# A change to a kernel

A Trainium2 kernel in raw Bass. Each change is traced through the code before it is run; then its result is given, and at the end why.

## The inputs

The reference program's inputs, by name, type and shape:

~~~text
x: float32 [2, 1024, 256]
ctx_1024: float32 [2, 77, 256]
g_xattn: float32 [2]
g_ffn: float32 [2]
L0_xattn_Wq: float32 [256, 256]
L0_xattn_Wk: float32 [256, 256]
L0_xattn_Wv: float32 [256, 256]
L0_xattn_lambda_q1: float32 [8]
L0_xattn_lambda_q2: float32 [8]
L0_xattn_lambda_k1: float32 [8]
L0_xattn_lambda_k2: float32 [8]
L0_ffn_W1: float32 [256, 64]
L0_ffn_b1: float32 [64]
L0_ffn_W2: float32 [64, 8]
L0_ffn_b2: float32 [8]
L0_ffn_Wa: float32 [8, 256, 1024]
L0_ffn_Wb: float32 [8, 1024, 256]
L1_xattn_Wq: float32 [256, 256]
L1_xattn_bq: float32 [256]
L1_xattn_Wo: float32 [256, 256]
L1_xattn_bo: float32 [256]
L1_ffn_w_gate: int32 [768, 256]
L1_ffn_w_up: int32 [768, 256]
L1_ffn_w_down: int32 [256, 768]
~~~

## The kernel

This version passes the check below. Parts that the changes do not touch are left out, as marked.

~~~python
from contextlib import ExitStack
import concourse.bass as bass
from concourse import mybir
F32 = mybir.dt.float32
F32R = mybir.dt.float32r
I32 = mybir.dt.int32
U32 = mybir.dt.uint32
ALU = mybir.AluOpType
ACT = mybir.ActivationFunctionType
AX_X = mybir.AxisListType.X
P = 128
B, T, D, S = 2, 1024, 256, 77
NT = 512
J = B * T // NT
TT = NT // P
KC = D // P
G = D // 32
HEADS = (32, 16)
NS = tuple(h // G for h in HEADS)
DV = 16
SCALE = (8 ** -0.5, 16 ** -0.5)
LAMBDA_INIT = 0.8
EPS = 1e-5
NZ, TOPK, RH, FF = 8, 3, 64, 1024
FC = FF // P
Z = B * TOPK
HID = 768
HC = HID // P
DEQ = 1.0 / 127.0
ATT0, FFN0, ATT1, FFN1 = range(4)
SMALL = 13
LAG = 2
ROWS = 96
WIDE = 64
def weave(main, side):
    out = []
    for n, step in enumerate(main):
        out.append(step)
        out += side.get(n, [])
    return out
def spread(side, steps, first, last):
    for i, s in enumerate(steps):
        side.setdefault(first + i * (last - first) // len(steps), []).append(s)
def attention_tile(a, j, side, filler, first, last, left):
    out, gaps = [], []
    def gap(u):
        if first <= u < last:
            gaps.append(len(out))
    for u in range(HEADS[a] // 2):
        out.append(("attend", a, j, u))
        gap(u)
        if u % 2:
            if left:
                done = left.pop(0)
                out.append(("values",) + done)
                gap(u)
                out.append(("outputs",) + done)
                if done[2] % 2:
                    out.append(("mix", a, done[1], done[2] // 2))
                gap(u)
            left.append((a, j, u // 2))
        out += side.get(u, [])
    at = {}
    if filler:
        for i, step in enumerate(filler):
            at.setdefault(gaps[i * len(gaps) // len(filler)], []).append(step)
    whole = list(at.get(0, []))
    for i, step in enumerate(out):
        whole.append(step)
        whole += at.get(i + 1, [])
    return whole
def attention_end(left):
    out = []
    while left:
        done = left.pop(0)
        out += [("values",) + done, ("outputs",) + done]
        if done[2] % 2:
            out.append(("mix", done[0], done[1], done[2] // 2))
    return out
def plan():
    def units(a):
        return 8 if a == 0 else 4
    def half_maxima(a, j, c):
        half = units(a) // 2
        return [("max", a, j, t, c * half + u) for t in range(TT) for u in range(half)] + [("negmax", a, j, c)]
    def maxima(a, j):
        return half_maxima(a, j, 0) + half_maxima(a, j, 1)
    def norm(stage, j):
        return [("stats", stage, j, t) for t in range(TT)] + [("norm", stage, j)]
    def norm_in(side, at, stage, j, gap, turn_gap):
        for i, step in enumerate(norm(stage, j)):
            side.setdefault(at + i // 2, []).append(step)
        side.setdefault(at + 2 + gap, []).append(("scale", stage, j))
        side.setdefault(at + 2 + gap + turn_gap, []).append(("turn", stage, j))
    def keys(a, first, last):
        return [("keys", a, i) for i in range(first, last)]
    def moves(a, j):
        return [("q_move", a, j, c) for c in range(KC)]
    steps = norm(ATT0, 0) + [("weights_split", 0), ("scale", ATT0, 0), ("turn", ATT0, 0), ("weights_split", 1),
                             ("query", 0, 0)] + moves(0, 0)
    steps += keys(0, 0, 5) + [("heads", 0)]
    steps += weave(half_maxima(0, 0, 0), {2: norm(ATT0, 1), 5: [("scale", ATT0, 1)], 8: [("turn", ATT0, 1)],
                                          11: [("query", 0, 1)] + moves(0, 1)})
    steps += [("coefficients",)]
    left = []
    for j in range(J):
        side = {}
        filler = maxima(0, j + 1) if j + 1 < J else []
        if j == 0:
            filler = half_maxima(0, 0, 1) + filler
# ... lines 111 to 114 left out
        if j + 2 < J:
            norm_in(side, 0, ATT0, j + 2, 2, 2)
            side.setdefault(8, []).append(("query", 0, j + 2))
            side.setdefault(9, []).append(("q_move", 0, j + 2, 0))
            side.setdefault(15, []).append(("q_move", 0, j + 2, 1))
        if j:
            norm_in(side, 8, FFN0, j - 1, 2, 2)
            side.setdefault(13, []).append(("residual", j - 1))
        if j == 2:
            side.setdefault(14, []).extend([("route", 0), ("zone_load", 0)])
# ... lines 125 to 127 left out
        steps += attention_tile(0, j, side, filler, 0, 14 if j else 16, left)
    steps += attention_end(left)
    steps += [("zone_load2", 0), ("heads", 1), ("zone_load", 1), ("zone_load2", 1)]
    side = {}
# ... lines 132 to 142 left out
    side.setdefault(12, []).append(("route", 1))
# ... lines 144 to 147 left out
    b1 = per * TOPK
# ... lines 149 to 152 left out
    spread(side, maxima(1, 0), b1 + 14, b1 + 27)
    spread(side, maxima(1, 1), b1 + 27, b1 + 43)
# ... lines 155 to 159 left out
    for j in range(J):
        side = {}
# ... lines 162 to 168 left out
        if j == 1:
# ... lines 170 to 174 left out
            side.setdefault(7, []).append(("q_move", 1, 3, 1))
        if j == 2:
            side.setdefault(6, []).append(("ffn_split", 2))
        filler = maxima(1, j + 1) if 0 < j < J - 1 else []
        if j:
            side.setdefault(7, []).extend([("turn_mix", j - 1), ("project", j - 1)])
        if j > 1:
            norm_in(side, 0, FFN1, j - 2, 1, 2)
        steps += attention_tile(1, j, side, filler, 1, 8, left)
    steps += attention_end(left)
    steps += norm(FFN1, 2)
    side = {0: [("scale", FFN1, 2)], 1: [("turn", FFN1, 2)], 3: [("turn_mix", 3)], 5: [("project", 3)],
            6: norm(FFN1, 3), 8: [("scale", FFN1, 3)], 10: [("turn", FFN1, 3)]}
# ... lines 188 to 193 left out
def slots_of(step):
    kind = step[0]
    n = {"turn": KC, "query": KC, "max": 1, "negmax": 1, "route": 2, "out": 2, "turn_mix": KC,
         "project": 2, "keys": 1}.get(kind, 0)
    return [step + (i,) for i in range(n)]
def flamingo(nc, x, ctx_t, g_x, g_f, wq0, wk0, wv0, lq1, lq2, lk1, lk2, w1, b1, w2, b2, wa, wb,
             wq1, bq, bq_c, bq_g, wo, bo, wg, wu, wd, ident_in, pick_in, out):
    PLAN = plan()
    order, aux, seen = {}, {}, {}
    home, uses, turn_now, banks, lent = {}, [0, 0, 0], 0, 3, []
    for step in PLAN:
        order[step] = seen.get(step[0], 0)
        seen[step[0]] = order[step] + 1
        if step[0] in ("zone", "gated"):
# ... lines 208 to 210 left out
        for key in slots_of(step):
# ... lines 212 to 218 left out
    before = {key for step in PLAN[:first_zone] for key in slots_of(step)}
    LENT = [[key for key in lent if key in before], [key for key in lent if key not in before]]
    ctx = ExitStack()
    with ctx:
        top = [16512]
        def at(name, shape, dt, offset):
            return nc.alloc_sbuf_tensor_at(name, shape, dt, offset=offset)
        def place(name, shape, dt):
            n = 4
            for s in shape[1:]:
                n *= s
            t = at(name, shape, dt, top[0])
            top[0] += -(-n // 32) * 32
            return t
        X = place("X", [P, J * TT, D], F32)
        XN = place("XN", [P, TT, D], F32)
        XH = place("XH", [P, J, KC, NT], F32R)
        XL = place("XL", [P, J, KC, NT], F32R)
        QH = place("QH", [P, KC, NT], F32R)
        QL = place("QL", [P, KC, NT], F32R)
        QG = [place(f"QG{i}", [P, G, NT], F32R) for i in range(2)]
# ... lines 240 to 243 left out
        KALL = [KA0, KA1]
        KA = [k[:, 0:B * h * S].rearrange("p (b h n) -> p b h n", b=B, h=h) for k, h in zip(KALL, HEADS)]
        KT1 = place("KT1", [P, G, B * S], F32R)
        V = [place(f"V{a}", [P, B, D // DV, DV + 1], F32) for a in range(2)]
        p_at = top[0]
        PB = [place(f"PB{i}", [P, 2, NT], F32) for i in range(2)]
        o_at = top[0]
        O = [place(f"O{i}", [P, 8, TT, 32], F32) for i in range(2)]
        MIX = place("MIX", [P, TT, D], F32)
        YS = place("YS", [P, KC, NT], F32)
# ... lines 254 to 258 left out
        NM = place("NM", [P, 2, TT, HEADS[0]], F32)
        NMT = place("NMT", [32 + HEADS[0] // 2, NT], F32R)
        ident = place("ident", [P, P], F32)
        pick = place("pick", [P, sum(NS)], F32)
        BOG = place("BOG", [P, D], F32)
        CF = place("CF", [P, HEADS[0]], F32)
        TG = place("TG", [P, 5], F32)
        GIN = place("GIN", [P, 4], F32)
        LAM2 = place("LAM2", [P, 6], F32)
        BQC = place("BQC", [P, KC], F32)
        BQD = place("BQD", [P, G], F32)
        ST = place("ST", [P, TT, 6], F32)
        MV = place("MV", [P, TT, 2], F32)
        RSTD = place("RSTD", [P, 4, TT], F32)
        AB = place("AB", [P, 2, TT], F32)
        NHALF = place("NHALF", [P, TT], F32)
        RZ = place("RZ", [P, 2, 8, TT], F32)
        POOLED = place("POOLED", [P, KC, J], F32)
        RHID = place("RHID", [RH, 2], F32)
        W1 = place("W1", [P, KC, RH], F32)
        W2 = place("W2", [RH, NZ], F32)
        B1 = place("B1", [RH, 1], F32)
        B2 = place("B2", [P, NZ], F32)
        RT = place("RT", [P, 6, 8], F32)
        RI = place("RI", [P, B, 8], U32)
        WK = place("WK", [P, B, TOPK], F32)
        big = top[0]
        WSA = place("WSA", [P, KC, FF], F32)
        WSB = place("WSB", [P, FC, D], F32)
        split_at = top[0]
        WAH = place("WAH", [P, KC, FF], F32R)
        WAL = place("WAL", [P, KC, FF], F32R)
        WBH = place("WBH", [P, FC, D], F32R)
        WBL = place("WBL", [P, FC, D], F32R)
# ... lines 293 to 296 left out
        WDH = place("WDH", [P, KC, G, 3, 32], F32R)
        WDL = place("WDL", [P, KC, G, 3, 32], F32R)
        WVH = place("WVH", [P, KC, D], F32R)
        WVL = place("WVL", [P, KC, D], F32R)
        CH = place("CH", [P, KC, B * S], F32R)
        CL = place("CL", [P, KC, B * S], F32R)
        CR = place("CR", [P, KC, B * S], F32)
        WOR = place("WOR", [P, KC, D], F32)
        assert top[0] <= pb3_at, top[0]
        top[0] = big
        WKR = place("WKR", [P, KC, D], F32)
        WVR = place("WVR", [P, KC, D], F32)
        WQR = place("WQR", [P, KC, D], F32)
        WQ1R = place("WQ1R", [P, KC, D], F32)
        BQR = place("BQR", [P, D], F32)
        BOR = place("BOR", [P, D], F32)
        LAM = place("LAM", [P, 4, 8], F32)
        pb_at = split_at - 8 * NT
        assert top[0] <= pb_at
        KT = [KT0, KT1]
# ... lines 317 to 319 left out
        WOH = at("WOH", [P, KC, D], F32R, wq_at)
        WOL = at("WOL", [P, KC, D], F32R, wq_at + 2048)
        HH = [at(f"HH{i}", [P, NT], F32R, p_at + 2048 * i) for i in range(2)]
        HL = [at(f"HL{i}", [P, NT], F32R, p_at + 4096 + 2048 * i) for i in range(2)]
        HF = [at(f"HF{i}", [P, NT], F32, ka_at + 4 * (B * HEADS[1] * S + WIDE) + 2048 * i) for i in range(2)]
        SG = [at(f"SG{i}", [P, NT], F32, qg1_at + 2048 * i) for i in range(2)]
        top[0] = big
        WI = [place(f"WI{i}", [P, KC * HID], I32) for i in range(2)]
        WGH = place("WGH", [P, KC, HID], F32R)
        WGL = place("WGL", [P, KC, HID], F32R)
        WUH = place("WUH", [P, KC, HID], F32R)
        WUL = place("WUL", [P, KC, HID], F32R)
        WNH = place("WNH", [P, HC, D], F32R)
        WNL = place("WNL", [P, HC, D], F32R)
        assert top[0] <= 229368, top[0]
        SC = ctx.enter_context(nc.psum_tensor("SC", [P, 2, 2, NT], F32))
        PV = ctx.enter_context(nc.psum_tensor("PV", [P, 2, NT], F32))
        AUX = ctx.enter_context(nc.psum_tensor("AUX", [P, 2, NT], F32))
        def sem(name):
            return ctx.enter_context(nc.semaphore(name))
# ... lines 340 to 343 left out
        q_moved = [[sem(f"q_moved{i}{c}") for c in range(KC)] for i in range(2)]
# ... lines 345 to 348 left out
        split_hi, split_done, split1_done = sem("split_hi"), sem("split_done"), sem("split1_done")
# ... lines 350 to 352 left out
        pool_set, keys_hi, ka_ready = sem("pool_set"), sem("keys_hi"), sem("ka_ready")
        stats_done = sem("stats_done")
        var_ready, rstd_ready, xn_ready = sem("var_ready"), sem("rstd_ready"), sem("xn_ready")
        hi_ready, qh_ready = sem("hi_ready"), sem("qh_ready")
# ... lines 357 to 364 left out
        qg_set = sem("qg_set")
        dve_step, pool_step = sem("dve_step"), sem("pool_step")
        added = sem("added")
        def filled(eng, key):
            eng.wait_ge(aux_ready, aux[key] + 1)
        def used(eng, key):
            eng.wait_ge(aux_free[home[key][0]], home[key][1] + 1)
        def bank(key):
            n = home[key][0]
            return AUX[:, n, :] if n < 2 else PV[:, 1, :]
        def frees(key):
            return aux_free[home[key][0]]
        units = [HEADS[a] // 2 for a in range(2)]
        def unit(a, j, u):
            return (J * units[0] if a else 0) + units[a] * j + u
        def probs(n):
            return PB[n % 4] if n % 4 < 2 else PB2[0 if n < A0_UNITS else 1][n % 4 - 2]
        def oct_of(a, j, o):
            return unit(a, j, 0) // 4 + o
        A0_UNITS, ALL_UNITS = unit(1, 0, 0), unit(1, J, 0)
        PER = 2 * FC
        ZSTEPS, GSTEPS = PER * Z, HC * J
        NORMS = [s for s in PLAN if s[0] == "norm"]
        OUTS = [s for s in PLAN if s[0] == "out"]
        EVACS = [s for s in PLAN if s[0] == "evac"]
        def zone_end_of(j):
            return PER * (TOPK * (j // 2) + TOPK - 1) + FC * (j % 2 + 1)
        block = ctx.enter_context(nc.Block())
        @block.sync
        def _(sp):
            def chunks(ap):
                return ap.rearrange("(c p) n -> p c n", p=P)
# ... lines 397 to 403 left out
            sp.dma_start(WOR[:, :, :], chunks(wo)).then_inc(wo_in, 16)
            sp.dma_start(W1[:, :, :], chunks(w1)).then_inc(wo_in, 16)
            for step in PLAN:
                kind = step[0]
                if kind == "q_move":
                    _, a, j, c = step
                    n = J * a + j
                    if n >= 2:
                        sp.wait_ge(sc_ready, unit((n - 2) // J, (n - 2) % J, 0) + units[(n - 2) // J] * (c + 1) // KC)
                    used(sp, ("query", a, j, c))
                    for r in range(4):
                        for q, src in enumerate((QH, QL, QH)):
                            sp.dma_start(QG[n % 2][32 * q:32 * q + 32, 4 * c + r, :].bitcast(F32),
                                         src[32 * r:32 * r + 32, c, :].bitcast(F32)).then_inc(q_moved[n % 2][c], 16)
                elif kind == "negmax":
                    _, a, j, c = step
                    n = J * a + j
                    used(sp, step + (0,))
                    if n < 2:
                        sp.wait_ge(qg_set, n + 1)
                    for g in range(G // KC):
                        at_g = 32 * c + NS[a] * g
                        sp.dma_start(QG[n % 2][ROWS:ROWS + NS[a], G // KC * c + g, :].bitcast(F32),
                                     NMT[at_g:at_g + NS[a], :].bitcast(F32)).then_inc(m_moved[n % 2][c], 16)
                elif kind == "zone_load":
                    z = step[1]
                    sp.wait_ge(r_done, z // TOPK + 1)
                    if z:
                        sp.wait_ge(zsplit_done, FC * z)
                    else:
                        used(sp, ("keys", 1, 4, 0))
# ... lines 435 to 460 left out
        def _(pool):
            def spread_row(ap):
                return ap.rearrange("(a n) -> a n", a=1).to_broadcast([P, ap.shape[0]])
# ... lines 464 to 472 left out
            def lo_part(dst, raw, hi):
                return pool.tensor_tensor(dst, raw, hi.bitcast(F32), ALU.subtract)
            pool.memset(NHALF[:, :], -0.5).then_inc(pool_set, 1)
            for v in V:
                pool.memset(v[:, :, :, DV:DV + 1], 1.0).then_inc(pool_set, 1)
            pool.wait_ge(pool_set, 3)
            for i, kt in enumerate(KT):
                if i:
                    pool.wait_ge(pool_set, 3 + i)
                pool.memset(kt[ROWS:P, :, :].bitcast(F32), 1.0).then_inc(pool_set, 1)
            pool.wait_ge(pool_set, 5)
            chain = 0
            for step in PLAN:
                kind = step[0]
                if kind == "norm":
# ... lines 488 to 491 left out
                    pool.wait_ge(pool_step, chain)
                    pool.tensor_tensor(RSTD[:, 3, :], RSTD[:, 2, :], RSTD[:, 1, :], ALU.mult).then_inc(rstd_ready, 1)
                elif kind == "residual":
                    j = step[1]
# ... lines 496 to 552 left out
        def _(act):
            copy, ident_f = ACT.Copy, ACT.Identity
            def dup_hi(raw):
                act.activation(WDH[:, :, :, :, :].rearrange("p c g q r -> p (c g) q r"),
                               raw[:, :, :].rearrange("p c (g r) -> p (c g) r", r=32).unsqueeze(2)
                               .to_broadcast([P, KC * G, 3, 32]), copy).then_inc(split_hi, 1)
            for dst, src in ((ident, ident_in), (pick, pick_in)):
                act.dma_start(dst[:, :], src).then_inc(const_in, 16)
            def gated_hi(s):
                act.wait_ge(hf_ready, s + 1)
                if s >= 2:
                    act.wait_ge(gy_done, s - 1)
                act.activation(HH[s % 2][:, :], HF[s % 2][:, :], copy).then_inc(ghh_ready, 1)
            for step in PLAN:
# ... lines 567 to 570 left out
                elif kind == "weights_split" and step[1] == 2:
                    act.wait_ge(wq1_in, 16)
                    act.activation(WQ1H[:, :, :], WQ1R[:, :, :], copy).then_inc(split_hi, 1)
                    filled(act, ("keys", 0, 4, 0))
                    dup_hi(WQ1R)
                elif kind == "weights_split":
                    act.wait_ge(kv_in, 48)
                    act.activation(CH[:, :, :], CR[:, :, :], copy).then_inc(split_hi, 1)
                    dup_hi(WKR)
                    act.activation(WVH[:, :, :], WVR[:, :, :], copy).then_inc(split_hi, 1)
                elif kind == "turn":
                    _, stage, j = step
# ... lines 583 to 634 left out
                elif kind == "attend":
# ... lines 636 to 642 left out
                    if a == 1 and n < A0_UNITS + 4:
                        act.wait_ge(y_done, ZSTEPS)
                    act.activation(probs(n)[0:S, :, :], SC[0:S, n % 2, :, :], ACT.Exp, scale=SCALE[a]).then_inc(exp_done, 1)
                elif kind == "wo_split":
                    act.wait_ge(wo_in, 32)
                    filled(act, ("query", 0, J - 1, KC - 1))
                    act.activation(WOH[:, :, :], WOR[:, :, :], copy).then_inc(wo_hi, 1)
                elif kind == "route":
# ... lines 651 to 653 left out
                    act.activation(RHID[:, b:b + 1], bank(key)[0:RH, 0:1], ACT.Tanh, bias=B1[:, :],
                                   scale=1.0 / T).then_inc(frees(key), 1)
                    act.wait_ge(r_max, b + 1)
                    act.activation(RT[:, 3, :], RT[:, 0, :], ACT.Exp, bias=RT[:, 2, 0:1],
                                   accum_out=RT[:, 2, 1:2]).then_inc(r_exp, 1)
                elif kind == "zone_split":
# ... lines 660 to 665 left out
                    else:
                        filled(act, ("keys", 1, 4, 0))
                        act.wait_ge(ka_ready, 1)
                        act.wait_ge(wo_done, 1)
                    act.activation(WAH[:, :, P * f:P * (f + 1)], WSA[:, :, P * f:P * (f + 1)], copy).then_inc(zsplit_hi, 1)
                    act.activation(WBH[:, f, :], WSB[:, f, :], copy,
                                   scale=WK[:, z // TOPK, z % TOPK:z % TOPK + 1]).then_inc(zsplit_hi, 1)
                elif kind == "zone":
                    s = step[1]
# ... lines 675 to 706 left out
                elif kind == "gated":
# ... lines 708 to 711 left out
                    else:
                        act.wait_ge(sc_ready, ALL_UNITS)
                    act.activation(SG[s % 2][:, :], SC[:, s % 2, 0, :], ACT.Silu, scale=DEQ).then_inc(silu_done, 1)
                    if s:
                        gated_hi(s - 1)
# ... lines 717 to 719 left out
        def _(dve):
            chain = [0]
            dve.memset(PV[:, :, :], 0.0).then_inc(pv_set, 1)
            for qg in QG:
                dve.memset(qg[ROWS:P, :, :].bitcast(F32), 0.0).then_inc(qg_set, 1)
            def link(ins):
                chain[0] += 1
                ins.then_inc(dve_step, 1)
                dve.wait_ge(dve_step, chain[0])
            def lo_part(dst, raw, hi):
                return dve.tensor_tensor(dst, raw, hi.bitcast(F32), ALU.subtract)
            def dup_lo(raw):
                for c in range(KC):
                    ins = lo_part(WDL[:, c, :, :, :],
                                  raw[:, c, :].rearrange("p (g r) -> p g r", r=32).unsqueeze(2).to_broadcast([P, G, 3, 32]),
                                  WDH[:, c, :, :, :])
                return ins
            def coefficients():
                dve.wait_ge(small_in, 16 * SMALL)
                link(dve.tensor_tensor(LAM[:, 0:2, :], LAM[:, 0:2, :], LAM[:, 2:4, :], ALU.mult))
                dve.tensor_reduce(LAM2[:, 0:2], LAM[:, 0:2, :], AX_X, ALU.add).then_inc(lam_sum, 1)
                link(dve.memset(CF[:, :], 1.0))
                dve.wait_ge(gates_done, 1)
                dve.wait_ge(lam_exp, 1)
                link(dve.scalar_tensor_tensor(LAM2[:, 4:5], LAM2[:, 3:4], LAMBDA_INIT, LAM2[:, 2:3],
                                              ALU.subtract, ALU.subtract))
                cf = CF[:, :].rearrange("p (h two) -> p h two", two=2)
                dve.tensor_scalar(cf[:, :, 0], cf[:, :, 0], TG[:, 0:1], None, ALU.mult)
                dve.tensor_scalar(cf[:, :, 1], cf[:, :, 1], TG[:, 0:1], LAM2[:, 4:5], ALU.mult, ALU.mult)
                dve.tensor_scalar(TG[:, 4:5], TG[:, 3:4], DEQ, None, ALU.mult)
                dve.tensor_scalar(BOG[:, :], BOR[:, :], TG[:, 1:2], None, ALU.mult).then_inc(coef_done, 1)
            def keys_by_head(a):
                dve.memset(KALL[a][:, B * HEADS[a] * S:B * HEADS[a] * S + WIDE].bitcast(F32), 0.0)
                for b in range(B):
                    for s in range(NS[a]):
                        dst = KA[a][:, b, :, :].rearrange("p (g s) n -> p g s n", s=NS[a])[:, :, s, :]
                        col = s + (NS[0] if a else 0)
                        ins = dve.tensor_scalar(dst, KT[a][:, :, b * S:(b + 1) * S].bitcast(F32),
                                                pick[:, col:col + 1], None, ALU.mult)
                ins.then_inc(ka_ready, 1)
            for step in PLAN:
                kind = step[0]
                if kind == "weights_split" and step[1] == 0:
                    dve.wait_ge(split_hi, 1)
                    lo_part(WQ0L[:, :, :], WQR[:, :, :], WQ0H[:, :, :]).then_inc(split_done, 1)
                elif kind == "weights_split" and step[1] == 1:
                    dve.wait_ge(split_hi, 2)
                    lo_part(CL[:, :, :], CR[:, :, :], CH[:, :, :])
                    dve.wait_ge(split_hi, 3)
                    dup_lo(WKR)
                    dve.wait_ge(split_hi, 4)
                    lo_part(WVL[:, :, :], WVR[:, :, :], WVH[:, :, :]).then_inc(split_done, 1)
                elif kind == "stats":
                    _, stage, j, t = step
# ... lines 774 to 834 left out
                elif kind == "heads":
                    a = step[1]
# ... lines 837 to 840 left out
                    else:
                        dve.wait_ge(sc_ready, A0_UNITS)
                    keys_by_head(a)
                elif kind == "query":
                    _, a, j = step
                    for c in range(KC):
                        key = step + (c,)
                        dve.wait_ge(qh_ready, KC * (J * a + j) + c + 1)
                        if a == 0:
                            ins = lo_part(QL[:, c, :], bank(key), QH[:, c, :])
# ... lines 851 to 877 left out
                elif kind == "wo_split":
                    dve.wait_ge(wo_hi, 1)
                    lo_part(WOL[:, :, :], WOR[:, :, :], WOH[:, :, :]).then_inc(wo_done, 1)
                elif kind == "route":
                    b = step[1]
                    key = step + (1,)
                    logits, top_l, aside, ex, top_p, prob = (RT[:, i, :] for i in range(6))
                    filled(dve, key)
                    dve.tensor_tensor(logits, bank(key)[:, 0:NZ], B2[:, :], ALU.add).then_inc(frees(key), 1)
                    used(dve, key)
                    link(dve.max(top_l, logits))
                    dve.tensor_scalar(aside[:, 0:1], top_l[:, 0:1], -1.0, None, ALU.mult).then_inc(r_max, 1)
                    dve.wait_ge(r_exp, b + 1)
                    link(dve.reciprocal(aside[:, 2:3], aside[:, 1:2]))
# ... lines 892 to 960 left out
        def _(pe):
            def fill(key):
                n, earlier = home[key]
                if earlier:
                    pe.wait_ge(aux_free[n], earlier)
                if key == LENT[0][0]:
                    pe.wait_ge(pv_set, 1)
                if key == LENT[1][0]:
                    pe.wait_ge(act_done, ZSTEPS)
                return bank(key)
            def product(ps, terms, start=True, stop=True):
                passes = [p for lh, ll, rh, rl in terms for p in ((lh, rh), (lh, rl), (ll, rh))]
                for i, (lhs, rhs) in enumerate(passes):
                    ins = pe.matmul(ps, lhs, rhs, start=start and i == 0, stop=stop and i == len(passes) - 1)
                return ins
            def attend_values(a, j, k):
                q = unit(a, j, 0) // 2 + k
                pe.wait_ge(exp_done, 2 * q + 2)
                if q == 0:
                    pe.wait_ge(pv_set, 1)
                if q >= 1:
                    pe.wait_ge(pv_out, q)
                for i in range(2):
                    p = probs(2 * q + i)[0:S, :, :].rearrange("s i (t q r) -> s i t q r", t=TT, r=32)
                    for n in range(1 if a == 0 else 2):
                        heads = slice(0, 2) if a == 0 else slice(n, n + 1)
                        v = V[a][0:S, j // 2, 2 * k + i if a == 0 else 4 * k + 2 * i + n, :]
                        at_h = P * (2 * i + n)
                        for r in range(4):
                            ins = pe.matmul(PV[32 * r:32 * r + DV + 1, 0, at_h:at_h + P * (heads.stop - heads.start)], v,
                                            p[:, heads, :, r, :], start=True, stop=True)
                ins.then_inc(pv_done, 1)
            def zone_out(s):
                z, nt, f = s // PER, s % PER // FC, s % FC
                pe.wait_ge(hl_ready, s + 1)
                first, last = z % TOPK == 0 and f == 0, z % TOPK == TOPK - 1 and f == FC - 1
                if first and z:
                    pe.wait_ge(ys_ready, nt + 1)
                for c in range(KC):
                    cols = slice(P * c, P * (c + 1))
                    ins = product(SC[:, nt, c, :], [(WBH[:, f, cols], WBL[:, f, cols], HH[s % 2][:, :], HL[s % 2][:, :])],
                                  start=first, stop=last)
                ins.then_inc(y_done, 1)
# ... lines 1004 to 1019 left out
            for step in PLAN:
# ... lines 1021 to 1028 left out
                elif kind == "keys":
                    _, a, i = step
                    if i == 0:
                        if a == 0:
                            pe.wait_ge(split_done, 2)
# ... lines 1034 to 1047 left out
                elif kind == "query":
# ... lines 1049 to 1052 left out
                    if a == 0:
                        pe.wait_ge(split_done, 1)
# ... lines 1055 to 1058 left out
                elif kind == "max":
# ... lines 1060 to 1062 left out
                    if t == 0 and u % half == 0:
                        pe.wait_ge(q_moved[n % 2][u // half], 16 * 12 * (n // 2 + 1))
                        pe.wait_ge(ka_ready, a + 1)
                    ps = fill(step + (0,))
# ... lines 1067 to 1083 left out
                elif kind == "attend":
                    _, a, j, u = step
                    n, m = unit(a, j, u), J * a + j
                    if u % (units[a] // KC) == 0:
                        pe.wait_ge(m_moved[m % 2][u // (units[a] // KC)], 16 * (G // KC) * (m // 2 + 1))
                    if a == 1 and n < A0_UNITS + 2:
                        pe.wait_ge(ys_ready, 3 + n - A0_UNITS)
                    if n >= 2:
                        pe.wait_ge(exp_done, n - 1)
                    for i in range(2):
# ... lines 1094 to 1100 left out
                elif kind == "route":
# ... lines 1102 to 1104 left out
                    key = step + (0,)
                    ps = fill(key)
# ... lines 1107 to 1112 left out
                    used(pe, key)
                    pe.matmul(fill(step + (1,))[:, 0:NZ], RHID[:, b:b + 1].to_broadcast([RH, P]), W2[:, :],
# ... lines 1115 to 1187 left out
def kernel(**inputs):
# ... lines 1189 to 1194 left out
    pick = np.zeros((P, sum(NS)), np.float32)
# ... lines 1196 to 1202 left out
    arrays = {
# ... lines 1204 to 1213 left out
        "bq_c": bq.reshape(KC, P).T, "bq_g": np.tile(bq.reshape(G, 32).T, (3, 1)),
# ... lines 1215 to 1221 left out
    for name, a in arrays.items():
        a = np.ascontiguousarray(a)
        fed[f"in_{name}"] = a
        args.append(nc.dram_tensor(f"in_{name}", a.shape, mybir.dt.from_np(a.dtype), kind="ExternalInput").ap())
    args.append(nc.dram_tensor("out_x", tiles.shape, F32, kind="ExternalOutput").ap())
# ... lines 1227 to 1231 left out
~~~

## The check

Each version is built for the chip and then run in the instruction-level simulator with its race detector on. The run must end, and the outputs must be finite and agree with the reference within bounds. A version can fail by a data race, a semaphore race, a deadlock, NaN or inf, wrong values, a read of memory that it has not written, or a refusal by the build. The simulator fills memory that was never written with NaN and refuses most reads of bytes that still belong to an earlier tile.

## Change 1, to the kernel above

~~~diff
--- before.py
+++ after.py
@@ -41,11 +41,10 @@
 def spread(side, steps, first, last):
     for i, s in enumerate(steps):
         side.setdefault(first + i * (last - first) // len(steps), []).append(s)
-def attention_tile(a, j, side, filler, first, last, left):
-    out, gaps = [], []
+def attention_tile(a, j, side, fillers, left):
+    out, gaps = [], {}
     def gap(u):
-        if first <= u < last:
-            gaps.append(len(out))
+        gaps.setdefault(u, []).append(len(out))
     for u in range(HEADS[a] // 2):
         out.append(("attend", a, j, u))
         gap(u)
@@ -61,9 +60,10 @@
             left.append((a, j, u // 2))
         out += side.get(u, [])
     at = {}
-    if filler:
+    for filler, first, last in fillers:
+        places = [g for u in range(first, last) for g in gaps[u]]
         for i, step in enumerate(filler):
-            at.setdefault(gaps[i * len(gaps) // len(filler)], []).append(step)
+            at.setdefault(places[i * len(places) // len(filler)], []).append(step)
     whole = list(at.get(0, []))
     for i, step in enumerate(out):
         whole.append(step)
@@ -80,11 +80,9 @@
 def plan():
     def units(a):
         return 8 if a == 0 else 4
-    def half_maxima(a, j, c):
+    def maxima(a, j, c):
         half = units(a) // 2
-        return [("max", a, j, t, c * half + u) for t in range(TT) for u in range(half)] + [("negmax", a, j, c)]
-    def maxima(a, j):
-        return half_maxima(a, j, 0) + half_maxima(a, j, 1)
+        return [("max", a, j, t, c * half + u) for t in range(TT) for u in range(half)]
     def norm(stage, j):
         return [("stats", stage, j, t) for t in range(TT)] + [("norm", stage, j)]
     def norm_in(side, at, stage, j, gap, turn_gap):
@@ -96,38 +94,40 @@
         return [("keys", a, i) for i in range(first, last)]
     def moves(a, j):
         return [("q_move", a, j, c) for c in range(KC)]
-    steps = norm(ATT0, 0) + [("weights_split", 0), ("scale", ATT0, 0), ("turn", ATT0, 0), ("weights_split", 1),
-                             ("query", 0, 0)] + moves(0, 0)
-    steps += keys(0, 0, 5) + [("heads", 0)]
-    steps += weave(half_maxima(0, 0, 0), {2: norm(ATT0, 1), 5: [("scale", ATT0, 1)], 8: [("turn", ATT0, 1)],
-                                          11: [("query", 0, 1)] + moves(0, 1)})
-    steps += [("coefficients",)]
+    steps = norm(ATT0, 0) + [("weights_split", 1), ("weights_split", 0), ("scale", ATT0, 0), ("turn", ATT0, 0)]
+    steps += keys(0, 0, 1) + [("query", 0, 0)] + moves(0, 0) + keys(0, 1, 5) + [("heads", 0, 0)]
+    steps += norm(ATT0, 1) + [("scale", ATT0, 1), ("turn", ATT0, 1)]
+    steps += maxima(0, 0, 0) + [("negmax", 0, 0, 0), ("query", 0, 1), ("coefficients",), ("heads", 0, 1)]
     left = []
     for j in range(J):
         side = {}
-        filler = maxima(0, j + 1) if j + 1 < J else []
-        if j == 0:
-            filler = half_maxima(0, 0, 1) + filler
+        fillers = [(maxima(0, j, 1), 0, 5)]
+        side.setdefault(5, []).append(("negmax", 0, j, 1))
+        if j + 1 < J:
+            fillers.append((maxima(0, j + 1, 0), 6, 13))
+            side.setdefault(13, []).append(("negmax", 0, j + 1, 0))
+            if j == 0:
+                side.setdefault(1, []).append(("q_move", 0, 1, 0))
+            side.setdefault(6, []).append(("q_move", 0, j + 1, 1))
         if j == 1:
             side.setdefault(1, []).append(("weights_split", 2))
             for i, step in enumerate(keys(1, 0, 5)):
                 side.setdefault(6 + 2 * i, []).append(step)
+        if j:
+            norm_in(side, 5, FFN0, j - 1, 1, 2)
+            side.setdefault(11, []).append(("residual", j - 1))
         if j + 2 < J:
-            norm_in(side, 0, ATT0, j + 2, 2, 2)
-            side.setdefault(8, []).append(("query", 0, j + 2))
-            side.setdefault(9, []).append(("q_move", 0, j + 2, 0))
-            side.setdefault(15, []).append(("q_move", 0, j + 2, 1))
-        if j:
-            norm_in(side, 8, FFN0, j - 1, 2, 2)
-            side.setdefault(13, []).append(("residual", j - 1))
+            norm_in(side, 9, ATT0, j + 2, 1, 2)
+            side.setdefault(15, []).extend([("query", 0, j + 2), ("q_move", 0, j + 2, 0)])
         if j == 2:
-            side.setdefault(14, []).extend([("route", 0), ("zone_load", 0)])
+            side.setdefault(12, []).append(("route", 0, 0))
+            side.setdefault(13, []).extend([("route", 0, 1), ("zone_load", 0)])
             side.setdefault(5, []).append(("wo_split",))
         if j == 3:
             spread(side, [("zone_split", 0, f) for f in range(FC // 2)], 10, 16)
-        steps += attention_tile(0, j, side, filler, 0, 14 if j else 16, left)
+        steps += attention_tile(0, j, side, fillers, left)
     steps += attention_end(left)
-    steps += [("zone_load2", 0), ("heads", 1), ("zone_load", 1), ("zone_load2", 1)]
+    steps += [("zone_load2", 0), ("heads", 1, 0), ("heads", 1, 1), ("zone_load", 1), ("zone_load2", 1)]
     side = {}
     per = 2 * FC
     for z in range(Z - 1):
@@ -140,7 +140,8 @@
     side.setdefault(1, []).extend(norm(FFN0, 3))
     side.setdefault(3, []).append(("scale", FFN0, 3))
     side.setdefault(5, []).extend([("turn", FFN0, 3), ("residual", 3)])
-    side.setdefault(12, []).append(("route", 1))
+    side.setdefault(12, []).append(("route", 1, 0))
+    side.setdefault(13, []).append(("route", 1, 1))
     for j in range(3):
         end = per * (TOPK * (j // 2) + TOPK - 1) + FC * (j % 2 + 1) - 1
         side.setdefault(end + LAG, []).append(("evac", FFN0, j))
@@ -150,15 +151,18 @@
     side.setdefault(b1 + 9, []).extend([("query", 1, 0)] + moves(1, 0))
     norm_in(side, b1 + 8, ATT1, 1, 1, 2)
     side.setdefault(b1 + 16, []).extend([("query", 1, 1)] + moves(1, 1))
-    spread(side, maxima(1, 0), b1 + 14, b1 + 27)
-    spread(side, maxima(1, 1), b1 + 27, b1 + 43)
+    for j in range(2):
+        for c in range(KC):
+            at = b1 + 14 + 14 * j + 7 * c
+            spread(side, maxima(1, j, c), at, at + 6)
+            side.setdefault(at + 7, []).append(("negmax", 1, j, c))
     side.setdefault(b1 + 43, []).extend(norm(ATT1, 2))
     side.setdefault(b1 + 45, []).append(("scale", ATT1, 2))
     side.setdefault(b1 + 47, []).append(("turn", ATT1, 2))
     steps += weave([("zone", s) for s in range(per * Z)], side)
     steps += [("zone_end",), ("evac", FFN0, 3), ("query", 1, 2), ("out", FFN0, 3)]
     for j in range(J):
-        side = {}
+        side, fillers = {}, []
         if j == 0:
             side.setdefault(0, []).extend(norm(ATT1, 3))
             side.setdefault(5, []).extend([("ffn_load", 0), ("ffn_load", 1)])
@@ -172,15 +176,21 @@
             side.setdefault(2, []).append(("ffn_load", 2))
             side.setdefault(6, []).append(("ffn_split", 1))
             side.setdefault(5, []).append(("q_move", 1, 3, 0))
-            side.setdefault(7, []).append(("q_move", 1, 3, 1))
         if j == 2:
             side.setdefault(6, []).append(("ffn_split", 2))
-        filler = maxima(1, j + 1) if 0 < j < J - 1 else []
+            side.setdefault(3, []).append(("q_move", 1, 3, 1))
+        if j > 1:
+            fillers.append((maxima(1, j, 1), 0, 2))
+            side.setdefault(2, []).append(("negmax", 1, j, 1))
+        if 0 < j < J - 1:
+            fillers.append((maxima(1, j + 1, 0), 3, 6))
+            side.setdefault(6, []).append(("negmax", 1, j + 1, 0))
         if j:
-            side.setdefault(7, []).extend([("turn_mix", j - 1), ("project", j - 1)])
+            side.setdefault(5, []).append(("turn_mix", j - 1))
+            side.setdefault(7, []).append(("project", j - 1))
         if j > 1:
-            norm_in(side, 0, FFN1, j - 2, 1, 2)
-        steps += attention_tile(1, j, side, filler, 1, 8, left)
+            norm_in(side, 0, FFN1, j - 2, 1, 1)
+        steps += attention_tile(1, j, side, fillers, left)
     steps += attention_end(left)
     steps += norm(FFN1, 2)
     side = {0: [("scale", FFN1, 2)], 1: [("turn", FFN1, 2)], 3: [("turn_mix", 3)], 5: [("project", 3)],
@@ -193,7 +203,7 @@
     return steps
 def slots_of(step):
     kind = step[0]
-    n = {"turn": KC, "query": KC, "max": 1, "negmax": 1, "route": 2, "out": 2, "turn_mix": KC,
+    n = {"turn": KC, "query": KC, "max": 1, "negmax": 1, "route": 1, "out": 2, "turn_mix": KC,
          "project": 2, "keys": 1}.get(kind, 0)
     return [step + (i,) for i in range(n)]
 def flamingo(nc, x, ctx_t, g_x, g_f, wq0, wk0, wv0, lq1, lq2, lk1, lk2, w1, b1, w2, b2, wa, wb,
@@ -362,7 +372,7 @@
         h_ready, act_done, hl_ready, y_done, ys_ready = (sem(n) for n in ("h_ready", "act_done", "hl_ready", "y_done", "ys_ready"))
         g_ready, silu_done, hf_ready, ghh_ready, ghl_ready, gy_done = (
             sem(n) for n in ("g_ready", "silu_done", "hf_ready", "ghh_ready", "ghl_ready", "gy_done"))
-        qg_set = sem("qg_set")
+        qg_set = [sem(f"qg_set{i}") for i in range(2)]
         dve_step, pool_step = sem("dve_step"), sem("pool_step")
         added = sem("added")
         def filled(eng, key):
@@ -411,7 +421,7 @@
                     if n >= 2:
                         sp.wait_ge(sc_ready, unit((n - 2) // J, (n - 2) % J, 0) + units[(n - 2) // J] * (c + 1) // KC)
                     used(sp, ("query", a, j, c))
-                    for r in range(4):
+                    for r in range(2 if n == 0 else 4):
                         for q, src in enumerate((QH, QL, QH)):
                             sp.dma_start(QG[n % 2][32 * q:32 * q + 32, 4 * c + r, :].bitcast(F32),
                                          src[32 * r:32 * r + 32, c, :].bitcast(F32)).then_inc(q_moved[n % 2][c], 16)
@@ -420,7 +430,7 @@
                     n = J * a + j
                     used(sp, step + (0,))
                     if n < 2:
-                        sp.wait_ge(qg_set, n + 1)
+                        sp.wait_ge(qg_set[n], 1)
                     for g in range(G // KC):
                         at_g = 32 * c + NS[a] * g
                         sp.dma_start(QG[n % 2][ROWS:ROWS + NS[a], G // KC * c + g, :].bitcast(F32),
@@ -481,6 +491,8 @@
                     pool.wait_ge(pool_set, 3 + i)
                 pool.memset(kt[ROWS:P, :, :].bitcast(F32), 1.0).then_inc(pool_set, 1)
             pool.wait_ge(pool_set, 5)
+            pool.memset(QG[1][ROWS:P, :, :].bitcast(F32), 0.0).then_inc(qg_set[1], 1)
+            pool.wait_ge(qg_set[1], 1)
             chain = 0
             for step in PLAN:
                 kind = step[0]
@@ -578,6 +590,14 @@
                     act.activation(CH[:, :, :], CR[:, :, :], copy).then_inc(split_hi, 1)
                     dup_hi(WKR)
                     act.activation(WVH[:, :, :], WVR[:, :, :], copy).then_inc(split_hi, 1)
+                elif kind == "q_move" and step[1:3] == (0, 0):
+                    c = step[3]
+                    act.wait_ge(qh_ready, c + 1)
+                    used(act, ("query", 0, 0, c))
+                    for r in range(2, 4):
+                        for q, src in enumerate((QH, QL, QH)):
+                            act.dma_start(QG[0][32 * q:32 * q + 32, 4 * c + r, :].bitcast(F32),
+                                          src[32 * r:32 * r + 32, c, :].bitcast(F32)).then_inc(q_moved[0][c], 16)
                 elif kind == "turn":
                     _, stage, j = step
                     for c in range(KC):
@@ -647,12 +667,14 @@
                     act.wait_ge(wo_in, 32)
                     filled(act, ("query", 0, J - 1, KC - 1))
                     act.activation(WOH[:, :, :], WOR[:, :, :], copy).then_inc(wo_hi, 1)
-                elif kind == "route":
+                elif kind == "route" and step[2] == 0:
                     b = step[1]
                     key = step + (0,)
                     filled(act, key)
                     act.activation(RHID[:, b:b + 1], bank(key)[0:RH, 0:1], ACT.Tanh, bias=B1[:, :],
                                    scale=1.0 / T).then_inc(frees(key), 1)
+                elif kind == "route":
+                    b = step[1]
                     act.wait_ge(r_max, b + 1)
                     act.activation(RT[:, 3, :], RT[:, 0, :], ACT.Exp, bias=RT[:, 2, 0:1],
                                    accum_out=RT[:, 2, 1:2]).then_inc(r_exp, 1)
@@ -665,7 +687,7 @@
                         act.wait_ge(y_done, PER * (z - 1) + FC + f + 1)
                     else:
                         filled(act, ("keys", 1, 4, 0))
-                        act.wait_ge(ka_ready, 1)
+                        act.wait_ge(ka_ready, 2)
                         act.wait_ge(wo_done, 1)
                     act.activation(WAH[:, :, P * f:P * (f + 1)], WSA[:, :, P * f:P * (f + 1)], copy).then_inc(zsplit_hi, 1)
                     act.activation(WBH[:, f, :], WSB[:, f, :], copy,
@@ -720,8 +742,7 @@
         def _(dve):
             chain = [0]
             dve.memset(PV[:, :, :], 0.0).then_inc(pv_set, 1)
-            for qg in QG:
-                dve.memset(qg[ROWS:P, :, :].bitcast(F32), 0.0).then_inc(qg_set, 1)
+            dve.memset(QG[0][ROWS:P, :, :].bitcast(F32), 0.0).then_inc(qg_set[0], 1)
             def link(ins):
                 chain[0] += 1
                 ins.then_inc(dve_step, 1)
@@ -748,26 +769,26 @@
                 dve.tensor_scalar(cf[:, :, 1], cf[:, :, 1], TG[:, 0:1], LAM2[:, 4:5], ALU.mult, ALU.mult)
                 dve.tensor_scalar(TG[:, 4:5], TG[:, 3:4], DEQ, None, ALU.mult)
                 dve.tensor_scalar(BOG[:, :], BOR[:, :], TG[:, 1:2], None, ALU.mult).then_inc(coef_done, 1)
-            def keys_by_head(a):
-                dve.memset(KALL[a][:, B * HEADS[a] * S:B * HEADS[a] * S + WIDE].bitcast(F32), 0.0)
-                for b in range(B):
-                    for s in range(NS[a]):
-                        dst = KA[a][:, b, :, :].rearrange("p (g s) n -> p g s n", s=NS[a])[:, :, s, :]
-                        col = s + (NS[0] if a else 0)
-                        ins = dve.tensor_scalar(dst, KT[a][:, :, b * S:(b + 1) * S].bitcast(F32),
-                                                pick[:, col:col + 1], None, ALU.mult)
+            def keys_by_head(a, b):
+                if b == 0:
+                    dve.memset(KALL[a][:, B * HEADS[a] * S:B * HEADS[a] * S + WIDE].bitcast(F32), 0.0)
+                for s in range(NS[a]):
+                    dst = KA[a][:, b, :, :].rearrange("p (g s) n -> p g s n", s=NS[a])[:, :, s, :]
+                    col = s + (NS[0] if a else 0)
+                    ins = dve.tensor_scalar(dst, KT[a][:, :, b * S:(b + 1) * S].bitcast(F32),
+                                            pick[:, col:col + 1], None, ALU.mult)
                 ins.then_inc(ka_ready, 1)
             for step in PLAN:
                 kind = step[0]
                 if kind == "weights_split" and step[1] == 0:
-                    dve.wait_ge(split_hi, 1)
+                    dve.wait_ge(split_hi, 4)
                     lo_part(WQ0L[:, :, :], WQR[:, :, :], WQ0H[:, :, :]).then_inc(split_done, 1)
                 elif kind == "weights_split" and step[1] == 1:
+                    dve.wait_ge(split_hi, 1)
+                    lo_part(CL[:, :, :], CR[:, :, :], CH[:, :, :])
                     dve.wait_ge(split_hi, 2)
-                    lo_part(CL[:, :, :], CR[:, :, :], CH[:, :, :])
+                    dup_lo(WKR)
                     dve.wait_ge(split_hi, 3)
-                    dup_lo(WKR)
-                    dve.wait_ge(split_hi, 4)
                     lo_part(WVL[:, :, :], WVR[:, :, :], WVH[:, :, :]).then_inc(split_done, 1)
                 elif kind == "stats":
                     _, stage, j, t = step
@@ -833,14 +854,15 @@
                 elif kind == "coefficients":
                     coefficients()
                 elif kind == "heads":
-                    a = step[1]
+                    _, a, b = step
                     for i in range(3):
                         used(dve, ("keys", a, i, 0))
                     if a == 0:
                         dve.wait_ge(const_in, 32)
+                        dve.wait_ge(pool_set, 5)
                     else:
                         dve.wait_ge(sc_ready, A0_UNITS)
-                    keys_by_head(a)
+                    keys_by_head(a, b)
                 elif kind == "query":
                     _, a, j = step
                     for c in range(KC):
@@ -878,9 +900,9 @@
                 elif kind == "wo_split":
                     dve.wait_ge(wo_hi, 1)
                     lo_part(WOL[:, :, :], WOR[:, :, :], WOH[:, :, :]).then_inc(wo_done, 1)
-                elif kind == "route":
+                elif kind == "route" and step[2] == 1:
                     b = step[1]
-                    key = step + (1,)
+                    key = step + (0,)
                     logits, top_l, aside, ex, top_p, prob = (RT[:, i, :] for i in range(6))
                     filled(dve, key)
                     dve.tensor_tensor(logits, bank(key)[:, 0:NZ], B2[:, :], ALU.add).then_inc(frees(key), 1)
@@ -1030,7 +1052,7 @@
                     _, a, i = step
                     if i == 0:
                         if a == 0:
-                            pe.wait_ge(split_done, 2)
+                            pe.wait_ge(split_done, 1)
                         else:
                             pe.wait_ge(split1_done, 3)
                     ps = fill(step + (0,))
@@ -1051,7 +1073,7 @@
                         used(pe, ("turn", ATT1 if a else ATT0, j, c))
                     wh, wl = (WQ1H, WQ1L) if a else (WQ0H, WQ0L)
                     if a == 0:
-                        pe.wait_ge(split_done, 1)
+                        pe.wait_ge(split_done, 2)
                     for c in range(KC):
                         cols = slice(P * c, P * (c + 1))
                         product(fill(step + (c,)), [(wh[:, k, cols], wl[:, k, cols], XH[:, j, k, :], XL[:, j, k, :])
@@ -1062,7 +1084,7 @@
                     half = units[a] // 4
                     if t == 0 and u % half == 0:
                         pe.wait_ge(q_moved[n % 2][u // half], 16 * 12 * (n // 2 + 1))
-                        pe.wait_ge(ka_ready, a + 1)
+                        pe.wait_ge(ka_ready, B * a + j // 2 + 1)
                     ps = fill(step + (0,))
                     for i in range(4 // NS[a]):
                         g = u * (4 // NS[a]) + i
@@ -1090,6 +1112,8 @@
                         pe.wait_ge(ys_ready, 3 + n - A0_UNITS)
                     if n >= 2:
                         pe.wait_ge(exp_done, n - 1)
+                    if u == units[a] - 1:
+                        pe.wait_ge(ka_ready, B * (a + 1))
                     for i in range(2):
                         h = 2 * u + i
                         at_h = (j // 2 * HEADS[a] + h) * S
@@ -1098,20 +1122,21 @@
                     ins.then_inc(sc_ready, 1)
                 elif kind == "values":
                     attend_values(*step[1:])
-                elif kind == "route":
+                elif kind == "route" and step[2] == 0:
                     b = step[1]
                     pe.wait_ge(wo_in, 32)
                     pe.wait_ge(small_in, 16 * SMALL)
-                    key = step + (0,)
-                    ps = fill(key)
+                    ps = fill(step + (0,))
                     cols = [(c, 2 * b + i) for c in range(KC) for i in range(2)]
                     for c in range(KC):
                         used(pe, ("turn", FFN0, 2 * b + 1, c))
                     for i, (c, j) in enumerate(cols):
                         ins = pe.matmul(ps[0:RH, 0:1], W1[:, c, :], POOLED[:, c, j:j + 1], start=i == 0, stop=i == len(cols) - 1)
                     ins.then_inc(aux_ready, 1)
-                    used(pe, key)
-                    pe.matmul(fill(step + (1,))[:, 0:NZ], RHID[:, b:b + 1].to_broadcast([RH, P]), W2[:, :],
+                elif kind == "route":
+                    b = step[1]
+                    used(pe, ("route", b, 0, 0))
+                    pe.matmul(fill(step + (0,))[:, 0:NZ], RHID[:, b:b + 1].to_broadcast([RH, P]), W2[:, :],
                               start=True, stop=True).then_inc(aux_ready, 1)
                 elif kind == "zone":
                     s = step[1]
~~~

### Trace

1. Hunks in order.
 - `attention_tile` takes several `(filler, first, last)` ranges.
 - `maxima` takes a half `c`, and `negmax` becomes a separate step.
 - The opening reorders `weights_split`, `keys` and `query`; `heads` carries a batch.
 - Attention 0 tiles move `q_move`, `norm_in`, `residual` and `route`. Zones spread four halves with `negmax`. Attention 1 moves `q_move(1,3,1)`, `turn_mix` and the FFN1 turn.
 - `slots_of("route")` becomes 1.
 - `qg_set` becomes two semaphores, with the QG[1] memset on Pool.
 - Half of the first QG move is issued from ACT.
 - `split_hi`, `split_done` and `ka_ready` counts change, and the last attend gains a wait.

2. Filler placement. `gap` records `len(out)` right after the attend, and `whole += at.get(i + 1, [])` inserts after element i. For j=0, `maxima(0,0,1)` (16 steps) goes to gaps u=0..4; `negmax(0,0,1)` is in `side[5]`, after them. Attend u=8 waits `m_moved[0][1]`. `maxima(0,1,0)` uses u=6..12 with `negmax` at 13. For a=1, j=2: max half 1 at u=0..1, negmax at 2, and attend u=4 needs it. Every negmax follows its own maxima and precedes its attend.

3. Do the QG moves precede the maxima that wait for them? `q_move(0,1,0)` is at tile 0 u=1; `max(0,1,0)` starts at u=6. `q_move(0,1,1)` is at u=6; `max(0,1,1)` is in tile 1. In a middle trip, `q_move(0,2,0)` at tile 0 u=15 waits for `sc_ready` 8, and `q_move(0,2,1)` at tile 1 u=6 waits for 16; both attends are earlier in the plan. Last trip: `q_move(1,3,0)` at tile 1 u=5 needs 4 attends of that tile, `q_move(1,3,1)` at tile 2 u=3 needs 8, and `max(1,3,1)` runs in tile 3. No cycle on SP. `negmax` has no `sc_ready` wait of its own, but SP has already passed the one in the matching `q_move`. The query and moves of (1,2) are partly left out; nothing is assumed of them.

4. The ACT half of the move. SP sends r=0,1 and ACT r=2,3, three DMAs each: 6+6=12, times 16 = 192, the value in `16 * 12 * (n // 2 + 1)` for n=0. Could a partial count pass? The Trainium skill's DMA page warns that in-flight DMAs sharing a semaphore mix their counts, but only the full sum is awaited here, so all twelve must land. Later increments (n=2) follow `sc_ready`, hence PE's wait. Sources: ACT waits `qh_ready` c+1, then `used(act, ("query",0,0,c))`, which the DVE frees at the QL write. Destinations 4c+2 and 4c+3 are disjoint from SP's. ACT is an HWDGE issuer. The guard on overwriting QH for (0,1) is left out, but it can only count the same 192.

5. Weight splits. ACT's order is CH, WDH, WVH, then WQ0H, so `split_hi` is 1,2,3,4 if the left-out branch increments once, as the old count of 1 required. DVE waits 1, 2, 3 and then 4. `split_done` 1 follows WVL and admits `keys`; 2 follows WQ0L and admits `query`. Both numbers swapped with the order.

6. `heads` by batch. Increments are (0,0)→1, (0,1)→2, (1,0)→3, (1,1)→4. Max waits `B*a + j//2 + 1`: 1,1,2,2, then 3,3,4,4. Does an attend of batch 0 touch batch 1 columns? `KALL` has a 64-column tail, so a wide read from the last head may cross: head 31 starts at 31*77=2387, and 128 columns end at 2515, past 2464; head 30 ends at 2438. The new `ka_ready` wait of `B*(a+1)` at u=units-1 covers that head. The tail memset runs with b=0, ahead of everything. Attend operands are partly left out, as are max operands; for a=0 four heads give 308 columns, and the last group ends at 2464, inside the batch. `zone_split` is raised to 2.

7. QG and KT initial values. QG[0] rows 96..127 are set by DVE, QG[1] by Pool; SP waits `qg_set[n]` ≥ 1 before the first negmax, and PE follows through `m_moved`. Each semaphore now has a single incrementer. KT rows 96..127 are Pool memsets, increments 4 and 5 of `pool_set` (NHALF 1, V 2, KT 2); `heads(0,·)` now waits 5. Closed.

8. Route split. Keys become `("route",b,0,0)` and `("route",b,1,0)`, one slot each. PE part 1 waits `used` on part 0, so RHID is written before it is read. DVE's `filled` uses its own step plus 0; ACT's exponential waits `r_max`, which DVE raises in the same step. `route(0,0)` at tile 2 u=12 needs turns FFN0 0 and 1; the latter is at 5+2+1+2=10. SP meets `negmax(0,3,0)` before `zone_load(0)` at 13, so its block on `r_done` holds nothing back that the route needs.

9. Norm buffers. In tile 1: FFN0 stats at 5..6, norm 7, scale 8, turn 10, residual 11; ATT0 stats 9..10, norm 11, scale 12, turn 14, query 15. Scale and turn of FFN0 both precede the next scale, so XN is used in turn. Residual still follows the scale that reads X. The previous tile's last mix comes at u=1, before the stats at 5.

10. `turn_mix(j-1)` at u=5 comes after `mix(1,j,0)` in the plan, as that mix pops at u=5. Can that overwrite MIX? In the old plan it was at 7, also behind that mix, so whatever guard lies in the left-out lines already had to order the two; the move shortens the distance only. FFN1 turn is now at 0+2+1+1=4, still before it. `project` stays at 7.

11. Zone section: b1=48. Max halves start at 62, 69, 76, 83, with negmax at 69, 76, 83, 90; at 69 the negmax is appended before the next half. The queries and moves at 57 and 64 precede 62 and 76. `wo_split` in tile 2 needs query(0,3), issued at tile 1 u=15.

12. Forecast: no failing place was found, and the counts changed together. The riskiest access is the last head's key read in batch 0 before batch 1 is built, closed by `pe.wait_ge(ka_ready, B * (a + 1))`. What remains is a left-out wait that might still carry an old count. The version should pass.

Verdict before the run: it passes the check (chance of passing: 83 in 100).

### Result

The version passed the check. It also gave the right result on a Trainium2 chip.

## Why change 1 passed

A near version failed with a data race:

~~~text
RaceCondition: Serialization hazard (Pool instruction with Q7 core 0 writing SBUF partitions 96-111 then Pool instruction with Q7 core 6 writing SBUF partitions 96-111): the earlier instruction is Pool instruction #10 and engine Pool is only synchronized with Pool instructions through #9 when the current instruction issues; two Q7 cores both reading, or both writing, the same 16 SBUF partitions at the same time can corrupt data and hang the Pool engine (seen on trn2 hardware). Make the Pool engine wait for the earlier instruction's completion before it issues the current one.
Earlier instruction:
[cut]
~~~

From that version to this one:

~~~diff
--- before.py
+++ after.py
@@ -107,5 +107,6 @@
             fillers.append((maxima(0, j + 1, 0), 6, 13))
             side.setdefault(13, []).append(("negmax", 0, j + 1, 0))
-            side.setdefault(1 if j == 0 else -1, []).append(("q_move", 0, j + 1, 0))
+            if j == 0:
+                side.setdefault(1, []).append(("q_move", 0, 1, 0))
             side.setdefault(6, []).append(("q_move", 0, j + 1, 1))
         if j == 1:
@@ -490,6 +491,7 @@
                     pool.wait_ge(pool_set, 3 + i)
                 pool.memset(kt[ROWS:P, :, :].bitcast(F32), 1.0).then_inc(pool_set, 1)
+            pool.wait_ge(pool_set, 5)
             pool.memset(QG[1][ROWS:P, :, :].bitcast(F32), 0.0).then_inc(qg_set[1], 1)
-            pool.wait_ge(pool_set, 5)
+            pool.wait_ge(qg_set[1], 1)
             chain = 0
             for step in PLAN:
~~~

The easiest place to break is the memset of `QG[1]`, new on Pool. `QG[1][ROWS:P, :, :]` starts at partition 96. Since Pool cores are counted from an operand's start partition (a settled fact, shown by the message), core 0 writes 96–111. A following Pool operation over all 128 partitions, such as `RSTD[:, 3, :]`, puts core 6 there. The skill's GPSIMD page says consecutive Pool instructions are not a barrier between Q7 cores, so the engine needs a wait on completion. `pool.wait_ge(qg_set[1], 1)`, directly behind the memset, gives it.

The near version issued this memset first and then waited only `pool_set` at 5, which counts the earlier memsets. The message fits: Pool is synchronized through #9, the memset is likely #10, and the later instruction is likely the first full-height Pool operation of the plan, in left-out lines. In the kernel before the change the last memsets, on `kt[ROWS:P, :, :]`, were covered by that `pool_set` wait, and the QG memsets ran on DVE.

The other differing lines are inert: steps stored under key -1 are never emitted by `side.get(u, [])`.

The trace in hindsight. The forecast was right. Decisive work was in steps 4 to 8: twelve DMAs of 16 make 192, `split_done` and `ka_ready` thresholds follow the new order, and the route keys match. Step 7 is incomplete: it settles QG[1] for SP and PE but not for the next Pool instruction, and never cites `pool.wait_ge(qg_set[1], 1)`, the line whose absence broke the near version. Step 12 names the last head's key read as riskiest; no run shows that risk. Step 5 rested on one unseen increment, step 6 on operands and step 10 on a guard left out. The passing run settles those doubts for this version as checked.

To carry over. When a memset starting at a high partition moves to Pool, check that Pool waits for that memset's own completion before its next instruction over other start partitions, since different Q7 cores can then touch the same 16 partitions.
